# Modulated causal linear attention block with top-two mixture-of-experts feed-forward

A Trainium2 kernel in raw Bass, and a series of changes to it. Each change is traced through the code, then its result is given.

The kernel walks 32 chunks of 128 tokens through a modulated normalisation, causal linear attention with a running state, and a second normalisation with a router. The engine queues follow the software-pipelined steps of `steps_a`, ordered by counting semaphores, while the expert weights are split into fp16 high and low parts that stay in SBUF. The vector queue then picks two experts per token, gives every pick a slot in blocks of 128 rows that belong to one expert, and writes each block's expert number to `block_e`. In `steps_c` GpSimd gathers a block's rows and the tensor queue uses the block's expert number as an offset into `w1hi`, `w1lo`, `w2hi` and `w2lo`. The product is scaled by the gates and added to the output by a scatter.

## The inputs

The reference program's inputs, by name, type and shape:

~~~text
L0_attn_x: float32 [8, 512, 256]
L0_attn_w_qkv: float32 [256, 768]
L0_attn_w_out: float32 [256, 256]
L0_ffn_router_w: float32 [8, 256]
L0_ffn_w1: float32 [8, 256, 1024]
L0_ffn_w2: float32 [8, 1024, 256]
L0_c: float32 [8, 256]
L0_wmod: float32 [256, 1536]
~~~

## The kernel

This version passes the check below. Parts that the changes do not touch are left out, as marked.

~~~python
from contextlib import ExitStack
import numpy as np
import concourse.bass as bass
from concourse import mybir
ALU = mybir.AluOpType
ACT = mybir.ActivationFunctionType
AX_X = mybir.AxisListType.X
F32 = mybir.dt.float32
F16 = mybir.dt.float16
I32 = mybir.dt.int32
U32 = mybir.dt.uint32
P = 128
B, S, D = 8, 512, 256
NH, HD = 16, 16
E, H = 8, 1024
KT = D // P
MT = H // P
CPB = S // P
NC = B * CPB
T = B * S
VW = HD + 1
HG = 8
EW = KT * H
PIECE = 2 * EW // CPB
MAXB = (2 * T + E * (P - 1)) // P
TB = MAXB + MAXB % 2
LN_EPS = 1e-5
DEN_MIN = 1e-6
TOP_EPS = 1e-9
GATE_MIN = 0.25
WS = 64.0
Q_SCALE = float(HD ** -0.25)
LAG_A = 5
LAG_C = 2
NOWHERE = 2 * T
UC = 4
class At:
    def __init__(self, b, c, unroll):
        self.unroll, self.b, self.c = unroll, b + c // unroll, c % unroll
        self.n = self.b * unroll + self.c
        self.p = self.c % 2
        self.pairs = self.b * (unroll // 2) + self.c // 2
    def back(self, k):
        return At(self.b, self.c - k, self.unroll)
    def inside(self, count):
        return not isinstance(self.n, int) or 0 <= self.n < count
def wait(eng, sem, value, most=None):
    if isinstance(value, int):
        if most is not None:
            value = min(value, most)
        if value <= 0:
            return
    eng.wait_ge(sem, value)
def adaln_block(nc, x, w_qkv, w_out, router_w, w1, w2, c_in, wmod, rope_cos, rope_sin, out):
    ctx = ExitStack()
    with ctx:
        def sb(name, shape, dt=F32):
            return ctx.enter_context(nc.sbuf_tensor(name, shape, dt))
        def sem(name):
            return ctx.enter_context(nc.semaphore(name))
        bank = [ctx.enter_context(nc.psum_tensor(f"bank{i}", [P, 512], F32)) for i in range(8)]
        mod_d = nc.dram_tensor("mod_rows", (B, 6 * D), F32, kind="Internal").ap()
        rows_d = nc.dram_tensor("ffn_rows", (T, 2 * D), F32, kind="Internal").ap()
        w1hi = sb("w1hi", [P, E * EW], F16)
        w1lo = sb("w1lo", [P, E * EW], F16)
        w2hi = sb("w2hi", [P, E * EW], F16)
        w2lo = sb("w2lo", [P, E * EW], F16)
        stage = sb("stage", [P, 2, PIECE])
        ident16 = sb("ident16", [P, P], F16)
        causal = sb("causal", [P, P])
        before = sb("before", [P, P], F16)
        ones = sb("ones", [P, P], F16)
        consts = sb("consts", [P, 2])
        eps, minus_half = consts[:, 0:1], consts[:, 1:2]
        cos_t = sb("cos_t", [P, CPB, HD // 2])
        sin_t = sb("sin_t", [P, CPB, 2, HD // 2])
        wqhi = sb("wqhi", [P, KT, 3 * D], F16)
        wqlo = sb("wqlo", [P, KT, 3 * D], F16)
        wohi = sb("wohi", [P, KT, D], F16)
        wolo = sb("wolo", [P, KT, D], F16)
        rwhi = sb("rwhi", [P, KT, E], F16)
        rwlo = sb("rwlo", [P, KT, E], F16)
        mod_a = sb("mod_a", [P, 2 * D])
        mod_g = sb("mod_g", [P, D])
        mod_b = sb("mod_b", [P, 2 * D])
        logits = sb("logits", [P, E, NC])
        xt = sb("xt", [P, 2 * CPB * D])
        st = sb("st", [P, 2, 6])
        mv = sb("mv", [P, 2, 2])
        var = sb("var", [P, 2])
        rstd = sb("rstd", [P, 2])
        h16 = sb("h16", [P, 2, D], F16)
        hT = sb("hT", [P, 2, D], F16)
        ra = sb("ra", [P, 2 * D])
        rb = sb("rb", [P, 2 * D])
        h = rb[:, 0:D]
        feat = sb("feat", [P, 2 * D])
        v16 = sb("v16", [P, CPB, 2, NH, VW], F16)
        qst = sb("qst", [P, NH, 4, HD], F16)
        kst = sb("kst", [P, NH, 4, HD], F16)
        qstT = sb("qstT", [P, 8 * P], F16)
        kstT = sb("kstT", [P, 8 * P], F16)
        am = sb("am", [P, 2, 2, 4 * P])
        amhi = sb("amhi", [P, 2, 2, 4 * P], F16)
        amlo = sb("amlo", [P, 2, 2, 4 * P], F16)
        state = sb("state", [P, 2, 2, NH * VW], F16)
        den = sb("den", [P, 2, NH])
        attn = ra[:, 0:D]
        a16 = sb("a16", [P, 2, D], F16)
        aT = sb("aT", [P, 2, D], F16)
        x1 = sb("x1", [P, 2, D])
        h2 = sb("h2", [P, D])
        h2_16 = sb("h2_16", [P, 2, 2, D], F16)
        h2T = sb("h2T", [P, 2, D], F16)
# ... lines 115 to 120 left out
        w_q = wqlo[:, :, :].rearrange("p k n -> p (k n)").bitcast(F32)
        block_e, gidx, sidx, cwT = (w_q[:, i * TB:(i + 1) * TB] for i in range(4))
        block_e, gidx, sidx = (t.bitcast(I32) for t in (block_e, gidx, sidx))
        gi = sb("gi", [P, UC], U32)
        si = sb("si", [P, UC], U32)
        xg = xt[:, :].rearrange("p (q n) -> p q n", q=UC)
        g32 = am[:, :, :, :].rearrange("p g o n -> p g (o n)")
        def halves(t):
            return t.rearrange("p (q n) -> p q n", q=2)
# ... lines 130 to 132 left out
        yw = x1
        b_rhs = qst[:, :, :, :].rearrange("p h c d -> p (h c d)").bitcast(F32)[:, 0:4 * TB].rearrange(
            "p (k q j) -> p k q j", k=2, q=2)
        b_one = kst[:, :, :, :].rearrange("p h c d -> p (h c d)").bitcast(F32)[:, 0:2 * P].rearrange(
# ... lines 137 to 155 left out
        def counters(prefix, names):
            return {k: sem(prefix + k) for k in names.split()}
# ... lines 158 to 176 left out
        c_ = counters("c_", "gi xT xTe hA hB gA gB glA glB y yw")
        s_g = [sem(f"s_g{q}") for q in range(UC)]
        s_sc = sem("s_sc")
        x_rows = x.rearrange("b s d -> (b s) d")
# ... lines 181 to 183 left out
        MOD = {k: i * D for i, k in enumerate(("sa", "ca", "ga", "sb", "cb", "gb"))}
        def x_slot(a):
            return xt[:, bass.ds((a.b % 2) * (CPB * D) + a.c * D, D)]
        def own(t, u):
            return t.rearrange("p (j u w) -> p j u w", u=2, w=VW)[64 * u:64 * u + 64, :, u, :]
        def steps_a(eng, step):
            for c in range(2 * CPB):
                step(At(0, c, CPB))
            with eng.Fori(2, B - 1) as b:
                for c in range(CPB):
                    step(At(b, c, CPB))
            for c in range(CPB + LAG_A):
                step(At(B - 1, c, CPB))
        def steps_c(eng, step):
            for c in range(UC):
                step(At(0, c, UC))
            with eng.Fori(1, MAXB // UC) as b:
                for c in range(UC):
                    step(At(b, c, UC))
            for c in range(MAXB % UC + LAG_C):
                step(At(MAXB // UC, c, UC))
        class Chain:
            def __init__(self, eng, sem_):
                self.eng, self.sem, self.n = eng, sem_, 0
            def __call__(self, ins):
                self.n += 1
                ins.then_inc(self.sem, 1)
                self.eng.wait_ge(self.sem, self.n)
        def piece(a, part):
            t = (w1hi, w1lo, w2hi, w2lo)[2 * (a.c // KT) + part]
            return t[:, bass.ds(a.b * EW + (a.c % KT) * PIECE, PIECE)]
        block = ctx.enter_context(nc.Block())
        marks = {}
        def carry(eng):
            eng.sem_inc(s_carry, 1)
        POOL_CONST = 16
        ACT_EXP, ACT_W, ACT_EXP2 = 1, 3, 4
        PE_T, PE_MOD, PE_RANK, PE_TABLE = 1, 2, 3, 4
        @block.vector
        def _(dve):
            link = Chain(dve, s_dve)
            v = nc.vector
            dve.wait_ge(s_act, ACT_EXP)
            link(v.tensor_scalar(c_exp, c_exp, 1.0, None, ALU.add))
            link(v.reciprocal(c_exp, c_exp))
            link(v.tensor_tensor(c_silu, c_raw, c_exp, ALU.mult))
            marks["silu"] = link.n
            dve.wait_ge(s_pe, PE_T)
            link(v.tensor_copy(cT, bank[0][:, 0:KT * B].rearrange("p (k b) -> p k b", k=KT)))
            rw_ps = bank[0][:, KT * B:KT * (B + E)].rearrange("p (k e) -> p k e", k=KT)
            link(v.tensor_scalar(rwhi[:, :, :], rw_ps, WS, None, ALU.mult))
            link(v.scalar_tensor_tensor(out=rwlo[:, :, :], in0=rw_ps, scalar=WS, in1=rwhi[:, :, :],
                                        op0=ALU.mult, op1=ALU.subtract))
# ... lines 237 to 258 left out
            def moments(src, k, done_stats, done, count):
                v.bn_stats(st[:, k, :], src).then_inc(done_stats, 1)
                wait(dve, done_stats, count)
                carry(dve)
                v.bn_aggr(mv[:, k, :], st[:, k, :]).then_inc(done, 1)
            def normalise(src, k, dst, rs, done, count):
                wait(dve, rs, count)
                v.tensor_scalar(dst, src, mv[:, k, 0:1], rstd[:, k:k + 1], ALU.subtract, ALU.mult)\
                    .then_inc(done, 1)
            def low(dst, src, high, done):
                v.tensor_tensor(dst, src, high, ALU.subtract).then_inc(a_[done], 1)
            def mask(m, g):
                wait(dve, a_[f"sc{g}"], m.n + 1)
                wait(dve, a_[f"ml{g}"], m.n)
                for odd in range(2):
                    last = v.tensor_tensor(am[:, g, odd, :].rearrange("p (h t) -> p h t", t=P),
                                           bank[5 + odd][:, :].rearrange("p (h t) -> p h t", t=P),
                                           causal[:, :].rearrange("p (u t) -> p u t", u=1).broadcast_to([P, 4, P]),
                                           ALU.mult)
                last.then_inc(a_[f"m{g}"], 1)
            def step(a):
# ... lines 280 to 295 left out
                if n0.inside(NC):
                    wait(dve, a_["whi"], n0.n + 1)
                    carry(dve)
                    v.scalar_tensor_tensor(out=piece(n0, 1), in0=stage[:, n0.p, :], scalar=WS,
                                           in1=piece(n0, 0), op0=ALU.mult, op1=ALU.subtract)\
                        .then_inc(a_["wlo"], 1)
                    wait(dve, a_["hhi"], n0.n + 1)
# ... lines 303 to 308 left out
                if n3.inside(NC):
# ... lines 310 to 312 left out
                    v.scalar_tensor_tensor(out=x1[:, n3.p, :], in0=bank[2][:, 0:D], scalar=1.0 / WS,
                                           in1=mod_g[:, :], op0=ALU.mult, op1=ALU.mult)\
                        .then_inc(a_["t1"], 1)
                if n1.inside(NC):
                    mask(n1, 0)
                if n0.inside(NC):
                    wait(dve, a_["vhi"], n0.n + 1)
                    v.scalar_tensor_tensor(out=v16[:, n0.c, 1, :, 0:HD],
                                           in0=bank[2][:, 0:D].rearrange("p (h d) -> p h d", d=HD), scalar=1.0 / WS,
                                           in1=v16[:, n0.c, 0, :, 0:HD], op0=ALU.mult, op1=ALU.subtract)\
                        .then_inc(a_["vlo"], 1)
                if n3.inside(NC):
                    wait(dve, a_["x1"], n3.n + 1)
                    v.bn_stats(st[:, 1, :], x1[:, n3.p, :]).then_inc(a_["st2"], 1)
                if n0.inside(NC):
# ... lines 328 to 333 left out
                    v.tensor_tensor(ra[:, :].rearrange("p (h d) -> p h d", d=half_d),
                                    bank[1][:, :].rearrange("p (h d) -> p h d", d=half_d),
                                    cos_t[:, n0.c:n0.c + 1, :].broadcast_to([P, 4 * NH, half_d]), ALU.mult)
                    for o in range(2):
                        last = v.tensor_tensor(rbv[:, :, o, :], qk[:, :, 1 - o, :],
                                               sin_t[:, n0.c, o:o + 1, :].broadcast_to([P, 2 * NH, half_d]),
                                               ALU.mult)
                    last.then_inc(a_["rope"], 1)
                if n3.inside(NC):
# ... lines 343 to 346 left out
                if n4.inside(NC):
                    wait(dve, a_["h2hi"], n4.n + 1)
                    low(h2_16[:, n4.p, 1, :], h2[:, :], h2_16[:, n4.p, 0, :], "h2lo")
                if n1.inside(NC) and n1.c < CPB - 1:
                    wait(dve, a_["sth"], (CPB - 1) * n1.b + n1.c + 1)
                    v.tensor_tensor(own(state[:, n1.p, 1, :], 0), own(bank[4][:, 0:NH * VW], 0),
# ... lines 353 to 358 left out
                if n2.inside(NC):
                    wait(dve, a_["pv1"], n2.n + 1)
                    v.tensor_scalar(den[:, 0, :], o[:, :, HD], DEN_MIN, None, ALU.max).then_inc(a_["den"], 1)
                if n0.inside(NC):
                    wait(dve, a_["exp"], n0.n + 1)
                    v.scalar_tensor_tensor(out=feat[:, :], in0=feat[:, :], scalar=1.0, in1=rb[:, :],
                                           op0=ALU.min, op1=ALU.add).then_inc(a_["f"], 1)
                if n2.inside(NC):
                    wait(dve, a_["den"], n2.n + 1)
# ... lines 368 to 370 left out
                    v.tensor_tensor(attn[:, :].rearrange("p (h d) -> p h d", d=HD), o[:, :, 0:HD],
                                    den[:, 1, :].rearrange("p (h u) -> p h u", u=1).broadcast_to([P, NH, HD]),
                                    ALU.mult).then_inc(a_["at"], 1)
            steps_a(dve, step)
            ec = [E, NC]
            def tile(k):
                return stage[:, :, :].rearrange("p q n -> p (q n)")[:, 256 * k:256 * (k + 1)]
            def full(k):
                return tile(k).rearrange("p (e i) -> p e i", e=E)
            def over_e(t):
                return t.rearrange("p e i -> p i e")
            def row(k):
                return small[:, k, :]
            def each_e(r):
                return r.rearrange("p (u i) -> p u i", u=1).broadcast_to([P] + ec)
            def each_i(r):
                return r.rearrange("p (e u) -> p e u", u=1).broadcast_to([P] + ec)
# ... lines 388 to 397 left out
            dve.wait_ge(s_act, ACT_EXP2)
            link(v.tensor_reduce(rs, over_e(prob), AX_X, ALU.add))
            link(v.reciprocal(rs, rs))
            link(v.tensor_tensor(prob, prob, each_e(rs), ALU.mult))
            for oh, m_ in ((oh1, m1), (oh2, m2)):
                if oh is oh2:
                    link(v.scalar_tensor_tensor(out=tile(0), in0=tile(2), scalar=-2.0, in1=tile(0),
                                                op0=ALU.mult, op1=ALU.add))
                link(v.tensor_reduce(m_, over_e(prob), AX_X, ALU.max))
                link(v.tensor_tensor(eq, prob, each_e(m_), ALU.is_equal))
                link(v.tensor_tensor(eq, eq, each_i(rev[:, :]), ALU.mult))
                link(v.tensor_reduce(best, over_e(eq), AX_X, ALU.max))
                link(v.tensor_tensor(oh, eq, each_e(best), ALU.is_equal))
            link(v.tensor_tensor(tile(5)[:, 0:E * NC // 2].bitcast(F16).rearrange("p (e i) -> p e i", e=E),
                                 oh1, oh2, ALU.add))
            marks["sel"] = link.n
            link(v.scalar_tensor_tensor(out=rs, in0=m1, scalar=TOP_EPS, in1=m2, op0=ALU.add, op1=ALU.add))
            link(v.reciprocal(rs, rs))
            for cw, m_ in ((cw1, m1), (cw2, m2)):
                link(v.scalar_tensor_tensor(out=cw, in0=m_, scalar=1.0 / WS, in1=rs,
                                            op0=ALU.mult, op1=ALU.mult))
            link(v.memset(w_ones, 1.0))
            dve.wait_ge(s_pe, PE_RANK)
            cum = tile(4)
            link(v.tensor_copy(tile(6), bank[2][:, 0:E * NC]))
            link(v.tensor_tensor_scan(cum, w_ones, tile(6), 0.0, ALU.mult, ALU.add))
            link(v.tensor_tensor(tile(7), bank[1][:, 0:E * NC], cum, ALU.add))
            link(v.tensor_tensor(tile(7), tile(7), tile(6), ALU.subtract))
            cum_e = full(4)[:, :, NC - 1]
            link(v.memset(start, 0.0))
            link(v.tensor_copy(start[:, 1:E], cum_e[:, 0:E - 1]))
            link(v.tensor_tensor(cnt, cum_e, start, ALU.subtract))
            link(v.tensor_tensor(full(6), each_i(cnt), each_e(tile_f[:, :]), ALU.is_gt))
            link(v.tensor_reduce(nblk, full(6), AX_X, ALU.add))
            link(v.tensor_tensor_scan(nblk_c, w_ones[:, 0:E], nblk, 0.0, ALU.mult, ALU.add))
            link(v.tensor_tensor(base, nblk_c, nblk, ALU.subtract))
            link(v.scalar_tensor_tensor(out=base, in0=base, scalar=float(P), in1=start,
                                        op0=ALU.mult, op1=ALU.subtract))
            link(v.tensor_tensor(slots, slots, each_i(base), ALU.add))
            for k, oh in enumerate((oh1, oh2)):
                link(v.tensor_tensor(oh, oh, slots, ALU.mult))
                link(v.tensor_reduce(slot_f[:, 1, k, :], over_e(oh), AX_X, ALU.add))
            link(v.tensor_copy(slot_i[:, 1, :, :], slot_f[:, 1, :, :]))
            link(v.tensor_scalar(slot_i[:, 0, :, :], slot_i[:, 1, :, :], 7, None, ALU.logical_shift_right))
            link(v.tensor_scalar(slot_i[:, 1, :, :], slot_i[:, 1, :, :], P - 1, None, ALU.bitwise_and))
            link(v.tensor_copy(slot_f[:, :, :, :], slot_i[:, :, :, :]))
            marks["slot"] = link.n
            fits = xt[:, 0:TB * E].rearrange("p (j e) -> p j e", e=E)
            link(v.tensor_tensor(fits, nblk_c.rearrange("p (u e) -> p u e", u=1).broadcast_to([P, TB, E]),
                                 iota_f[:, 0:TB].rearrange("p (j u) -> p j u", u=1).broadcast_to([P, TB, E]),
                                 ALU.is_le))
            link(v.tensor_reduce(cwT[:, :], fits, AX_X, ALU.add))
            link(v.tensor_scalar(block_e[:, :], cwT[:, :], float(E - 1), None, ALU.min))
            marks["block_e"] = link.n
            def pair(i, n):
                for k in range(2):
                    wait(dve, b_["mm"], n * 2 + k - 1)
                    for q, val in enumerate((id1[:, bass.ds(i, 1)], small[:, 5 + k, bass.ds(i, 1)])):
                        v.tensor_scalar(b_rhs[:, k, q, :], iota_f[:, 0:TB], slot_f[:, 0, k, bass.ds(i, 1)],
                                               val, ALU.is_equal, ALU.mult)
                    v.tensor_scalar(b_one[:, k, :], iota_f[:, :], slot_f[:, 1, k, bass.ds(i, 1)], None,
                                    ALU.is_equal).then_inc(b_["a"], 1)
            pair(0, 0)
            with dve.Fori(1, NC) as i:
                pair(i, i)
            dve.wait_ge(s_pe, PE_TABLE)
            table = bank[7][:, 0:2 * TB].rearrange("p (q j) -> p q j", q=2)
            pad, tok = b_rhs[:, 0, 0, :], b_rhs[:, 0, 1, :]
            link(v.tensor_copy(cwT[:, :], table[:, 1, :]))
            link(v.tensor_scalar(tok, table[:, 0, :], -1.0, None, ALU.add))
            link(v.tensor_scalar(pad, table[:, 0, :], 0.0, float(NOWHERE + 1), ALU.is_equal, ALU.mult))
            link(v.tensor_scalar(gidx[:, :], tok, 0.0, None, ALU.max))
            link(v.tensor_tensor(sidx[:, :], tok, pad, ALU.add))
            def load_gi(m):
                wait(dve, s_g[m.c], 16 * m.b)
                v.tensor_copy(gi[:, m.c:m.c + 1], gidx[:, bass.ds(m.n, 1)]).then_inc(c_["gi"], 1)
            for c in range(3):
                load_gi(At(0, c, UC))
            dve.wait_ge(c_["xT"], 1)
            v.tensor_copy(x16[:, 0, :], bank[0][:, 0:D].bitcast(F16)).then_inc(c_["xTe"], 1)
            def step_c(a):
                m = a.back(2)
                if m.inside(MAXB):
                    wait(dve, s_sc, 16 * (m.n - 1))
                    v.tensor_copy(si[:, m.c:m.c + 1], sidx[:, bass.ds(m.n, 1)])
                    wait(dve, c_["y"], m.n + 1)
                    v.scalar_tensor_tensor(out=yw[:, m.p, :], in0=bank[1 + m.p][:, 0:D],
                                           scalar=cwT[:, bass.ds(m.n, 1)], in1=xg[:, m.c, D:2 * D],
                                           op0=ALU.mult, op1=ALU.mult).then_inc(c_["yw"], 1)
                m = a.back(-3)
                if m.inside(MAXB):
                    load_gi(m)
                m = a.back(-1)
                if m.inside(MAXB):
                    wait(dve, c_["xT"], m.n + 1)
                    wait(dve, c_["hB"], m.n - 1)
                    v.tensor_copy(x16[:, m.p, :], bank[7 * m.p][:, 0:D].bitcast(F16)).then_inc(c_["xTe"], 1)
                if a.inside(MAXB):
                    for g, ready, done in ((0, "gA", "glA"), (1, "gB", "glB")):
                        wait(dve, c_[ready], a.n + 1)
                        wait(dve, c_["y"], a.n - 1)
                        h_ = slice(g * 512, g * 512 + 512)
                        v.tensor_tensor(glo[:, a.p, h_], g32[:, a.p, h_], ghi[:, a.p, h_], ALU.subtract)\
                            .then_inc(c_[done], 1)
            steps_c(dve, step_c)
        @block.gpsimd
        def _(pool):
# ... lines 505 to 530 left out
            def root(k, ready, mid, done, count):
                wait(pool, ready, count)
                g.tensor_tensor(var[:, k:k + 1], mv[:, k, 1:2], eps[:, :], ALU.add).then_inc(mid, 1)
                wait(pool, mid, count)
                g.tensor_tensor(rstd[:, k:k + 1], var[:, k:k + 1], minus_half[:, :], ALU.pow)\
                    .then_inc(done, 1)
            def modulate(t, m, rows, mid, done):
                g.tensor_tensor(t, t, rows[:, D:2 * D], ALU.mult).then_inc(a_[mid], 1)
                wait(pool, a_[mid], m.n + 1)
                g.tensor_tensor(t, t, rows[:, 0:D], ALU.add).then_inc(a_[done], 1)
            def scores_low(m, group):
                wait(pool, a_[f"mh{group}"], m.n + 1)
                wait(pool, a_[f"pv{group}"], m.n)
                g.tensor_tensor(amlo[:, group, :, :], am[:, group, :, :], amhi[:, group, :, :], ALU.subtract)\
                    .then_inc(a_[f"ml{group}"], 1)
            def step(a):
# ... lines 547 to 561 left out
                if n3.inside(NC):
                    wait(pool, a_["t1"], n3.n + 1)
                    g.tensor_tensor(x1[:, n3.p, :], x1[:, n3.p, :], x_slot(n3), ALU.add).then_inc(a_["x1"], 1)
                if n4.inside(NC):
                    if n4.c == 0:
# ... lines 567 to 569 left out
                if n0.inside(NC):
                    wait(pool, a_["rope"], n0.n + 1)
                    g.tensor_tensor(ra[:, :], ra[:, :], rb[:, :], ALU.add).then_inc(a_["R"], 1)
                if n1.inside(NC):
                    scores_low(n1, 0)
# ... lines 575 to 583 left out
            def gather(m):
                wait(pool, c_["gi"], m.n + 1)
                wait(pool, c_["yw"], m.n - 3)
                carry(pool)
                g.indirect_dma_start(xg[:, m.c, :], None, rows_d,
                                     bass.IndirectOffsetOnAxis(ap=gi[:, m.c:m.c + 1], axis=0))\
                    .then_inc(s_g[m.c], 16)
            gather(At(0, 0, UC))
            gather(At(0, 1, UC))
            def step_c(a):
                m = a.back(2)
                if m.inside(MAXB):
                    wait(pool, c_["yw"], m.n + 1)
                    wait(pool, s_sc, 16 * m.n)
                    carry(pool)
                    g.indirect_dma_start(out_rows, bass.IndirectOffsetOnAxis(ap=si[:, m.c:m.c + 1], axis=0),
                                         yw[:, m.p, :], None, bounds_check=T - 1, oob_is_err=False,
                                         compute_op=ALU.add).then_inc(s_sc, 16)
                m = a.back(-2)
                if m.inside(MAXB):
                    gather(m)
            steps_c(pool, step_c)
            pool.wait_ge(s_sc, 16 * MAXB)
        @block.scalar
        def _(act):
            v = nc.scalar
            def copy(out_, in_, scale=1.0):
                return v.activation(out_, in_, ACT.Copy, scale=scale)
# ... lines 612 to 618 left out
            def scores_high(m, g):
                wait(act, a_[f"m{g}"], m.n + 1)
                wait(act, a_[f"pv{g}"], m.n)
                copy(amhi[:, g, :, :], am[:, g, :, :]).then_inc(a_[f"mh{g}"], 1)
# ... lines 623 to 693 left out
            def step_c(a):
                if a.inside(MAXB):
                    for g, ready, done, freed in ((0, "hA", "gA", "glA"), (1, "hB", "gB", "glB")):
                        src = bank[3 + 2 * a.p + g][:, :]
                        h_ = slice(g * 512, g * 512 + 512)
                        wait(act, c_[ready], a.n + 1)
                        wait(act, c_[freed], a.n - 1)
                        v.activation(g32[:, a.p, h_], src, ACT.Gelu, scale=1.0 / WS)
                        wait(act, c_["y"], a.n - 1)
                        v.activation(ghi[:, a.p, h_], src, ACT.Gelu, scale=1.0 / WS).then_inc(c_[done], 1)
            steps_c(act, step_c)
        @block.tensor
        def _(pe):
            t = nc.tensor
            def mm3(dst, xhi_, xlo_, whi, wlo, start=True, stop=True):
                t.matmul(dst, xhi_, whi, start=start, stop=False)
                t.matmul(dst, xhi_, wlo, start=False, stop=False)
                return t.matmul(dst, xlo_, whi, start=False, stop=stop)
# ... lines 712 to 727 left out
            def scores(g, name):
                for h in range(HG * g, HG * g + HG):
                    j, odd = h // 2, h % 2
                    rows = slice(64 * odd, 64 * odd + 64)
                    cols = slice(j * P, j * P + P)
                    o = (j % 4) * P
                    last = t.matmul(bank[5 + odd][:, o:o + P], kstT[rows, cols], qstT[rows, cols],
                                    start=True, stop=True)
                last.then_inc(a_[name], 1)
            def earlier(m):
                for j in range(NH // 2):
                    two = slice(2 * j * VW, (2 * j + 2) * VW)
                    for i in range(2):
                        t.matmul(bank[7][:, two], qstT[:, j * P:(j + 1) * P], state[:, 1 - m.p, i, two],
                                 start=(j == i == 0), stop=False, skip_group_check=True)
            def attend(m, g):
                wait(pe, a_[f"ml{g}"], m.n + 1)
                for h_ in range(HG * g, HG * g + HG):
                    o = bank[7][:, h_ * VW:(h_ + 1) * VW]
                    q = slice(h_ // 2 % 4 * P, (h_ // 2 % 4 + 1) * P)
                    hi, lo = amhi[:, g, h_ % 2, q], amlo[:, g, h_ % 2, q]
                    vhi, vlo = v16[:, m.c, 0, h_, :], v16[:, m.c, 1, h_, :]
                    t.matmul(o, hi, vhi, start=(m.c == 0), stop=False, skip_group_check=True)
                    t.matmul(o, hi, vlo, start=False, stop=False, skip_group_check=True)
                    last = t.matmul(o, lo, vhi, start=False, stop=True, skip_group_check=True)
                last.then_inc(a_[f"pv{g}"], 1)
            def transpose_parts(dst, src, n=2 * KT):
                for j in range(n):
                    last = t.transpose(dst[:, :].bitcast(F16)[:, j * P:(j + 1) * P], src[:, j * P:(j + 1) * P],
                                       ident16[:, :])
                return last
            def flat3(t_):
                return t_.rearrange("p q n -> p (q n)")
            def flat4(t_):
                return t_.rearrange("p h c d -> p (h c d)")
            def product(dst, xT_, whi, wlo, n):
                for k in range(KT):
                    c_k = slice(k * P, (k + 1) * P)
                    last = mm3(dst, xT_[:, 0, c_k], xT_[:, 1, c_k], whi[:, k, n], wlo[:, k, n],
                               start=(k == 0), stop=(k == KT - 1))
                return last
            def bank_free(a, *users):
                for name, back in users:
                    m = a.back(back)
                    if m.inside(NC):
                        wait(pe, a_[name], m.n + 1)
                        return
            def step(a):
# ... lines 776 to 802 left out
                if n0.inside(NC):
# ... lines 804 to 807 left out
                    product(bank[1][:, :], hT, wqhi, wqlo, slice(0, 2 * D)).then_inc(a_["qk"], 1)
                if n1.inside(NC) and n1.c < CPB - 1:
                    wait(pe, a_["vlo"], n1.n + 1)
                    wait(pe, a_["stl"], (CPB - 1) * n1.b + n1.c)
# ... lines 812 to 822 left out
                if n2.inside(NC):
                    attend(n2, 1)
                if n4.inside(NC):
                    wait(pe, a_["h2lo"], n4.n + 1)
                    bank_free(a, ("hTe", 0), ("aTe", 3), ("lge", 5))
                    transpose_parts(bank[0], flat3(h2_16[:, n4.p, :, :])).then_inc(a_["h2T"], 1)
                if n1.inside(NC):
                    wait(pe, a_["at"], n1.n)
                    if n1.c > 0:
                        wait(pe, a_["stl"], (CPB - 1) * n1.b + n1.c)
                        earlier(n1)
                    attend(n1, 0)
            steps_a(pe, step)
            flat = stage[:, :, :].rearrange("p q n -> p (q n)")
            sel = flat[:, 5 * 256:5 * 256 + 128].bitcast(F16)
            pe.wait_ge(s_dve, marks["sel"])
            t.matmul(bank[1][:, 0:E * NC], before[:, :], sel, start=True, stop=True)
            t.matmul(bank[2][:, 0:E * NC], ones[:, :], sel, start=True, stop=True).then_inc(s_pe, 1)
            def pair(i, n, first=False, final=False):
                for k in range(2):
                    wait(pe, b_["a"], n * 2 + k + 1)
                    last = t.matmul(bank[7][:, 0:2 * TB], b_one[:, k, :],
                                    b_rhs[:, k, :, :].rearrange("p q j -> p (q j)"),
                                    start=(first and k == 0), stop=(final and k == 1))
                    last.then_inc(b_["mm"], 1)
            pair(0, 0, first=True)
            with pe.Fori(1, NC - 1) as i:
                pair(i, i)
            pair(NC - 1, NC - 1, final=True)
            pe.wait_ge(b_["mm"], 2 * NC)
            pe.sem_inc(s_pe, 1)
            def xT(m):
                wait(pe, s_g[m.c], 16 * (m.b + 1))
                wait(pe, c_["xTe"], m.n - 1)
                transpose_parts(bank[7 * m.p], xg[:, m.c, 0:D].bitcast(F16)).then_inc(c_["xT"], 1)
            pe.wait_ge(s_dve, marks["block_e"])
            pe.wait_ge(a_["whi"], NC)
            pe.wait_ge(a_["wlo"], NC)
            xT(At(0, 0, UC))
            expert = {}
            def step_c(a):
                if a.c == 0:
                    for c in range(-1, UC):
                        m = At(a.b, c, UC)
                        if m.inside(MAXB):
                            expert[c] = pe.value_load(block_e[0:1, bass.ds(m.n, 1)], min_val=0, max_val=E - 1)
                if a.back(-1).inside(MAXB):
                    xT(a.back(-1))
                if a.inside(MAXB):
                    e = expert[a.c]
                    wait(pe, c_["xTe"], a.n + 1)
                    for mt in range(MT):
                        g, q = mt // 4, mt % 4
                        if q == 0:
                            wait(pe, c_["gA" if g == 0 else "gB"], a.n - 1)
                        dst = bank[3 + 2 * a.p + g][:, q * P:(q + 1) * P]
                        for k in range(KT):
                            w_ = bass.ds(e * EW + (k * H + mt * P), P)
                            c_k = slice(k * P, (k + 1) * P)
                            last = mm3w(dst, w1hi[:, w_], w1lo[:, w_], x16[:, a.p, c_k], x16[:, a.p, D:2 * D][:, c_k],
                                        start=(k == 0), stop=(k == KT - 1))
                        if q == 3:
                            last.then_inc(c_["hA" if g == 0 else "hB"], 1)
                m = a.back(1)
                if m.inside(MAXB):
                    e = expert[a.c - 1]
                    wait(pe, c_["yw"], m.n - 1)
                    for mt in range(MT):
                        if mt % 4 == 0:
                            wait(pe, c_["glA" if mt == 0 else "glB"], m.n + 1)
                        w_ = bass.ds(e * EW + mt * D, D)
                        c_m = slice(mt * P, (mt + 1) * P)
                        last = mm3(bank[1 + m.p][:, 0:D], ghi[:, m.p, c_m], glo[:, m.p, c_m], w2hi[:, w_], w2lo[:, w_],
                                   start=(mt == 0), stop=(mt == MT - 1))
                    last.then_inc(c_["y"], 1)
            def mm3w(dst, whi, wlo, xhi_, xlo_, start, stop):
                t.matmul(dst, whi, xhi_, start=start, stop=False)
                t.matmul(dst, whi, xlo_, start=False, stop=False)
                return t.matmul(dst, wlo, xhi_, start=False, stop=stop)
            steps_c(pe, step_c)
        @block.sync
        def _(sp):
            def load_x(a):
                wait(sp, a_["xn"], a.n - CPB + 1)
                carry(sp)
                sp.dma_start(x_slot(a), x_rows[bass.ds(a.n * P, P), :]).then_inc(s_x[a.c], 16)
            def load_mod(dst, b, lo, done):
                sp.dma_start(dst[:, :], mod_d[bass.ds(b, 1), lo * D:lo * D + dst.shape[1]].broadcast_to(
                    [P, dst.shape[1]])).then_inc(done, 16)
            def load_piece(a):
                wait(sp, a_["wlo"], a.n - 1)
                if a.c < KT:
                    src = w1_v[:, bass.ds(a.b, 1), a.c, :].rearrange("p e h -> p (e h)")
                    dst = stage[:, a.p, :]
                else:
                    q = MT // 2
                    src = w2_v[:, bass.ds(a.b, 1), (a.c - KT) * q:(a.c - KT + 1) * q, :].rearrange(
                        "p e m d -> p (e m) d")
                    dst = stage[:, a.p, :].rearrange("p (m d) -> p m d", m=q)
                carry(sp)
                sp.dma_start(dst, src).then_inc(s_w[a.p], 16)
            sp.dma_start(c_raw, c_in).then_inc(s_ld["c"], 16)
            sp.dma_start(wmod_raw, wmod.rearrange("(k p) n -> p k n", p=P)).then_inc(s_ld["wmod"], 16)
            sp.dma_start(rw_raw, router_w).then_inc(s_ld["rw"], 16)
            load_x(At(0, 0, CPB))
            load_x(At(0, 1, CPB))
            sp.dma_start(wq_raw, w_qkv.rearrange("(k p) n -> p k n", p=P)).then_inc(s_ld["wq"], 16)
            sp.dma_start(cos_t[:, :, :], rope_cos).then_inc(s_ld["cos"], 16)
# ... lines 931 to 937 left out
            load_mod(mod_b, 0, 3, s_modb)
            load_piece(At(0, 0, CPB))
            sp.dma_start(rows_d.rearrange("(b s) n -> b s n", b=B)[:, :, D:2 * D],
                         mod_d[:, MOD["gb"]:MOD["gb"] + D].rearrange("b (u d) -> b u d", u=1).broadcast_to([B, S, D]))\
                .then_inc(s_gb, 16)
            def step(a):
                n3, n4 = a.back(3), a.back(4)
                first = isinstance(a.b, int) and a.n < 2 * CPB
                if a.c == 0 and a.inside(NC) and not (first and a.b == 0):
                    wait(sp, a_["h"], a.n)
                    carry(sp)
                    load_mod(mod_a, a.b, 0, s_moda)
                if n3.c == 0 and n3.inside(NC) and not (first and n3.n == 0):
                    wait(sp, a_["t1"], n3.n)
                    carry(sp)
                    load_mod(mod_g, n3.b, 2, s_modg)
                if n4.c == 0 and n4.inside(NC) and not (first and n4.n == 0):
                    wait(sp, a_["h2"], n4.n)
                    carry(sp)
# ... lines 957 to 961 left out
                if n3.inside(NC):
                    wait(sp, a_["x1"], n3.n + 1)
                    carry(sp)
                    sp.dma_start(out_rows[bass.ds(n3.n * P, P), :], x1[:, n3.p, :]).then_inc(s_out[n3.p], 16)
                if n4.inside(NC):
                    wait(sp, a_["h2lo"], n4.n + 1)
                    carry(sp)
                    sp.dma_start(rows_d[bass.ds(n4.n * P, P), 0:D],
                                 h2_16[:, n4.p, :, :].rearrange("p q n -> p (q n)").bitcast(F32))\
                        .then_inc(s_row[n4.p], 16)
            steps_a(sp, step)
_INS = ["L0_attn_x", "L0_attn_w_qkv", "L0_attn_w_out", "L0_ffn_router_w", "L0_ffn_w1", "L0_ffn_w2",
        "L0_c", "L0_wmod"]
def rope_tables():
    hd2 = HD // 2
    inv = (np.float32(1.0) / np.float32(10000.0) ** (np.arange(hd2, dtype=np.float32) / np.float32(hd2)))
    ang = np.arange(S, dtype=np.float32)[:, None] * inv.astype(np.float32)[None, :]
    scale = np.float32(Q_SCALE / WS)
    cos, sin = np.cos(ang) * scale, np.sin(ang) * scale
    by_place = lambda t: np.ascontiguousarray(
        t.reshape((CPB, P) + t.shape[1:]).swapaxes(0, 1), dtype=np.float32)
    return by_place(cos), by_place(np.stack([-sin, sin], axis=1))
def kernel(**inputs):
    import concourse.bacc as _bacc
    from concourse.bass_utils import run_bass_kernel_spmd as _run
    nc = _bacc.Bacc("TRN2", target_bir_lowering=False, num_devices=1)
    arrays = {f"in_{name}_dram": np.ascontiguousarray(inputs[name]) for name in _INS}
    arrays["rope_cos"], arrays["rope_sin"] = rope_tables()
    args = [nc.dram_tensor(name, a.shape, mybir.dt.from_np(a.dtype), kind="ExternalInput").ap()
            for name, a in arrays.items()]
    args.append(nc.dram_tensor("out_dram", (B, S, D), F32, kind="ExternalOutput").ap())
    adaln_block(nc, *args)
    r = _run(nc, [arrays], core_ids=[0])
    return r.results[0]["out_dram"]
~~~

## The check

Each version is built for the chip and then run in the instruction-level simulator with its race detector on. The run must end, and the outputs must be finite and agree with the reference within bounds. A version can fail by a data race (a PSUM bank conflict among them), a semaphore race, a deadlock, NaN or inf, wrong values, a read of memory that it has not written, or a refusal by the build. The simulator fills memory that was never written with NaN and refuses most reads of bytes that still belong to an earlier tile.

## Change 1, to the kernel above

~~~diff
--- before.py
+++ after.py
@@ -859,17 +859,11 @@
             pe.wait_ge(a_["whi"], NC)
             pe.wait_ge(a_["wlo"], NC)
             xT(At(0, 0, UC))
-            expert = {}
             def step_c(a):
-                if a.c == 0:
-                    for c in range(-1, UC):
-                        m = At(a.b, c, UC)
-                        if m.inside(MAXB):
-                            expert[c] = pe.value_load(block_e[0:1, bass.ds(m.n, 1)], min_val=0, max_val=E - 1)
                 if a.back(-1).inside(MAXB):
                     xT(a.back(-1))
                 if a.inside(MAXB):
-                    e = expert[a.c]
+                    e = pe.value_load(block_e[0:1, bass.ds(a.n, 1)], min_val=0, max_val=E - 1)
                     wait(pe, c_["xTe"], a.n + 1)
                     for mt in range(MT):
                         g, q = mt // 4, mt % 4
@@ -885,7 +879,7 @@
                             last.then_inc(c_["hA" if g == 0 else "hB"], 1)
                 m = a.back(1)
                 if m.inside(MAXB):
-                    e = expert[a.c - 1]
+                    e = pe.value_load(block_e[0:1, bass.ds(m.n, 1)], min_val=0, max_val=E - 1)
                     wait(pe, c_["yw"], m.n - 1)
                     for mt in range(MT):
                         if mt % 4 == 0:
~~~

The change drops the `expert` table that `step_c` on the tensor queue filled once per four blocks, and calls `pe.value_load` on `block_e` before each of the two products instead. Two things are to be checked: whether the tensor engine's registers suffice for all the values loaded in the unrolled body and tail, and whether `a.n` and `m.n` select the same block's expert for both products.

One trip of the loop calls `step_c` four times, and each call now issues two loads, eight in all. The first `e` is last used by the `mm3w` calls that end in `hB`; the name is then bound again, and the second `e` is last used by the `mm3` calls that end in `c_["y"]`. One loaded value is therefore in use at a time, where `expert` kept five from `a.c == 0` on. The demand on registers falls. With `max_val=E - 1` the furthest column is 7 * 2048 + 1920 + 128 = 16384, the width of `w1hi`.

Block n meets its first product where `a.n` is n and its second one step later, where `m = a.back(1)`. At `a.c == 0`, `At` turns c = -1 into the previous group's c = 3, so `m.n` is still `a.n` - 1. Both loads read word n of `block_e`, with n from 0 to 70 of 72 words. `pe.wait_ge(s_dve, marks["block_e"])` orders them behind the write, and `gidx`, `sidx` and `cwT` occupy other slices. Each block gets one expert for both products.

Verdict: it passes the check.

Result: the version passed the check.

## Change 2, to the kernel above

~~~diff
--- before.py
+++ after.py
@@ -447,7 +447,16 @@
                                  iota_f[:, 0:TB].rearrange("p (j u) -> p j u", u=1).broadcast_to([P, TB, E]),
                                  ALU.is_le))
             link(v.tensor_reduce(cwT[:, :], fits, AX_X, ALU.add))
-            link(v.tensor_scalar(block_e[:, :], cwT[:, :], float(E - 1), None, ALU.min))
+            link(v.tensor_scalar(cwT[:, :], cwT[:, :], float(E - 1), None, ALU.min))
+            four = cwT.rearrange("p (g c) -> p g c", c=UC)
+            digits = xt[:, 1024:1024 + TB // UC]
+            link(v.tensor_copy(digits, four[:, :, UC - 1]))
+            for c in range(UC - 2, -1, -1):
+                link(v.scalar_tensor_tensor(out=digits, in0=digits, scalar=float(E), in1=four[:, :, c],
+                                            op0=ALU.mult, op1=ALU.add))
+            link(v.scalar_tensor_tensor(out=digits[:, 1:], in0=four[:, 0:-1, UC - 1], scalar=float(E ** UC),
+                                        in1=digits[:, 1:], op0=ALU.mult, op1=ALU.add))
+            link(v.tensor_copy(block_e[:, 0:TB // UC], digits))
             marks["block_e"] = link.n
             def pair(i, n):
                 for k in range(2):
@@ -861,11 +870,11 @@
             xT(At(0, 0, UC))
             expert = {}
             def step_c(a):
-                if a.c == 0:
-                    for c in range(-1, UC):
-                        m = At(a.b, c, UC)
-                        if m.inside(MAXB):
-                            expert[c] = pe.value_load(block_e[0:1, bass.ds(m.n, 1)], min_val=0, max_val=E - 1)
+                if a.c == 0 and a.inside(MAXB):
+                    five = pe.value_load(block_e[0:1, bass.ds(a.b, 1)], min_val=0, max_val=E ** (UC + 1) - 1)
+                    for c in (*range(UC), -1):
+                        expert[c] = five % E
+                        five = five // E
                 if a.back(-1).inside(MAXB):
                     xT(a.back(-1))
                 if a.inside(MAXB):
~~~

The change packs five expert numbers into each `block_e` word as base-`E` digits, and has the tensor queue load one word per four blocks and split it. Two things are to be checked: whether each word stays exact and its digits come out in the order that `expert` is indexed, and whether the values from `%` and `//` give correct, bounded weight offsets within the available registers.

`four` views the 72 words of `cwT` as 18 groups of four, each clamped to 7. The chain starts with column 3 and multiplies by 8 while adding columns 2, 1 and 0, giving f0 + 8 f1 + 64 f2 + 512 f3; the last step adds 4096 times the previous group's column 3. The largest word is 32767, and the Trainium skill's page "VectorE: DVE Perf Modes" gives exact integers below 2^24. Each `link` waits for its own increment, so every step reads a finished `digits`. `digits` starts at column 1024 of `xt`, past the 576 columns of `fits`, and the last use of those `xt` rows is behind the `a_["x1"]` waits.

The tensor queue peels digits in the order 0, 1, 2, 3, -1, which is f0 to f3 and then block 4b - 1. Words 0 to 17 are read, all written before `marks["block_e"]`. Group 0 has a zero for -1, and `m.inside(MAXB)` bars its use. Every remainder is at most 7, so offsets end at column 16384. One loaded value per group replaces five, and the five remainders kept from it are no more than the five values that `expert` held before.

Verdict: it passes the check.

Result: the version passed the check.

## Change 3, to the kernel above

~~~diff
--- before.py
+++ after.py
@@ -869,7 +869,7 @@
                 if a.back(-1).inside(MAXB):
                     xT(a.back(-1))
                 if a.inside(MAXB):
-                    e = expert[a.c]
+                    e = pe.value_load(block_e[0:1, bass.ds(a.n, 1)], min_val=0, max_val=E - 1)
                     wait(pe, c_["xTe"], a.n + 1)
                     for mt in range(MT):
                         g, q = mt // 4, mt % 4
@@ -885,7 +885,7 @@
                             last.then_inc(c_["hA" if g == 0 else "hB"], 1)
                 m = a.back(1)
                 if m.inside(MAXB):
-                    e = expert[a.c - 1]
+                    e = pe.value_load(block_e[0:1, bass.ds(m.n, 1)], min_val=0, max_val=E - 1)
                     wait(pe, c_["yw"], m.n - 1)
                     for mt in range(MT):
                         if mt % 4 == 0:
~~~

The change keeps the loads that fill `expert` at `a.c == 0`, but has both products load their expert from `block_e` with `pe.value_load`. Two things are to be checked: whether the tensor engine has registers for the five grouped loads together with the per-product loads, and whether the indices `a.n` and `m.n` stay within the written entries of `block_e` at every step.

A loop trip now issues five grouped loads at `a.c == 0` and eight more, two in each of four `step_c` calls. After the diff neither product reads `expert`, so a grouped value has no use beyond its own load. The first `e` is last used by the `mm3w` calls and the second by the `mm3` calls, and each is bound again before the next product. The products thus need one loaded value at a time, fewer than the five that `expert` kept in use for them.

`steps_c` walks `a.n` from 0 to 72: four calls, 16 trips of four for b from 1 to 16, and five tail calls. In the loop `inside` is true for a runtime n, and `a.n` spans 4 to 67 and `m.n` 3 to 66. Outside it the guards are plain integers: `m.n` = -1 is refused at the first step, `a.n` stops at 70, `m.n` reaches 70 at `a.n` = 71, and step 72 does neither product. `block_e[:, :]` has 72 written words, and `pe.wait_ge(s_dve, marks["block_e"])` stands before all the loads. Both products of block n read word n.

Verdict: it passes the check.

Result: the version passed the check.

## Change 4, on top of change 1

~~~diff
--- before.py
+++ after.py
@@ -859,11 +859,17 @@
             pe.wait_ge(a_["whi"], NC)
             pe.wait_ge(a_["wlo"], NC)
             xT(At(0, 0, UC))
+            expert = {}
             def step_c(a):
+                if a.c == 0 and a.inside(MAXB):
+                    five = pe.value_load(block_e[0:1, bass.ds(a.b, 1)], min_val=0, max_val=E ** (UC + 1) - 1)
+                    for c in (*range(UC), -1):
+                        expert[c] = five % E
+                        five = five // E
                 if a.back(-1).inside(MAXB):
                     xT(a.back(-1))
                 if a.inside(MAXB):
-                    e = pe.value_load(block_e[0:1, bass.ds(a.n, 1)], min_val=0, max_val=E - 1)
+                    e = expert[a.c]
                     wait(pe, c_["xTe"], a.n + 1)
                     for mt in range(MT):
                         g, q = mt // 4, mt % 4
@@ -879,7 +885,7 @@
                             last.then_inc(c_["hA" if g == 0 else "hB"], 1)
                 m = a.back(1)
                 if m.inside(MAXB):
-                    e = pe.value_load(block_e[0:1, bass.ds(m.n, 1)], min_val=0, max_val=E - 1)
+                    e = expert[a.c - 1]
                     wait(pe, c_["yw"], m.n - 1)
                     for mt in range(MT):
                         if mt % 4 == 0:
~~~

The change replaces the two per-product loads by one `pe.value_load` of `block_e` at `a.b` per four blocks, splitting the value into base-`E` digits for `expert`. Two things are to be checked: whether the vector queue leaves in `block_e[0:1, a.b]` a word holding those five experts in that digit order, and whether the register arithmetic for `five` yields bounded weight offsets the build accepts.

In the version it starts from, the vector queue fills the words with `link(v.tensor_scalar(block_e[:, :], cwT[:, :], float(E - 1), None, ALU.min))`. Word j is the number of experts whose `nblk_c` is at most j, clamped to 7: one plain expert number per block. The diff leaves that line alone, yet the tensor queue now loads word `a.b`, 0 to 17. For a word w of at most 7, `five % E` is w and `five // E` is 0. So `expert[0]` is the expert of block `a.b`, and `expert[1]`, `expert[2]`, `expert[3]` and `expert[-1]` are all 0.

The remainders stay within 0 to 7 and the offsets end at column 16384, so the addresses are legal and the waits are as they were. The weights are not the right ones. A token's two picks differ, so expert 0 owns at most 4096 rows, 32 blocks, and every word from 32 on is at least 1. The 8192 picks fill at least 64 blocks. Block 33, at b = 8 and c = 1, is multiplied by expert 0's weights in both products, and the scatter adds that to the output.

Verdict: it gives wrong values.

Result: the version gave wrong values.

~~~text
output 0 (8, 512, 256): relative error 2.967e-01 (under 2e-2 is asked for); farthest at (7, 73, 45): 0.8718801736831665 for -0.9503182172775269
~~~
